# A change to a kernel

A Trainium2 kernel in raw Bass. Each change is traced through the code before it is run; then its result is given, and at the end why.

## The inputs

From the reference program:

~~~python
kernel_name = 'mk_adj_preln_d4_adj_r2_6e7de7'
~~~

The reference program's inputs, by name, type and shape:

~~~text
x: float32 [1354, 256]
adj: float32 [1354, 1354]
L0_gnn_t: float32 [1]
L0_gnn_weight: float32 [256, 256]
L1_gnn_W1: float32 [256, 64]
L1_gnn_W2: float32 [64, 64]
L1_gnn_W3: float32 [256, 64]
L1_gnn_U1: float32 [2, 256, 256]
L1_gnn_U2: float32 [2, 256, 256]
L1_gnn_U3: float32 [2, 256, 256]
L1_gnn_gamma: float32 [256]
L1_gnn_beta: float32 [256]
L2_gnn_Wq: float32 [256, 2048]
L2_gnn_Wk: float32 [256, 2048]
L2_gnn_Wv: float32 [256, 2048]
L2_gnn_Wout: float32 [2048, 256]
L3_gnn_W_sa: float32 [256, 256]
L3_gnn_a_sa: float32 [1, 512]
L3_gnn_W_gcnb: float32 [256, 256]
L3_gnn_b_gcnb: float32 [256]
L3_gnn_Wa: float32 [1, 512]
L3_gnn_ba: float32 [1]
L3_gnn_Wb: float32 [1, 512]
L3_gnn_bb: float32 [1]
~~~

## The kernel

This version passes the check below. Parts that the changes do not touch are left out, as marked.

~~~python
import numpy as np
import concourse.bass as bass
from concourse import mybir
from contextlib import ExitStack
N, D, HEADS, D_ATTN, STEPS = 1354, 256, 8, 64, 2
P = 128
T = -(-N // P)
KD = D // P
ROWS = [min(P, N - t * P) for t in range(T)]
BANK = 512
CHUNKS = [(c * BANK, min(BANK, N - c * BANK)) for c in range(-(-N // BANK))]
QUADS = [range(4 * b, min(4 * b + 4, T)) for b in range(len(CHUNKS))]
LN_EPS = 1e-5
P_NUC = 0.9
MASKED = -1e6
SPAN = float(np.log(N / (1 - P_NUC)) + 0.05)
SEARCH = 24
FAST = (9, 11)
HN = (N + HEADS - 2 + HEADS - 1) // HEADS
# ... lines 20 to 26 stand in the diff
def graph_layers(nc, x_in, adj, t_gate, W0, W1, W2, W3, U1, U2, U3, gamma, beta, Wq, Wk, Wv, Wout,
                 W_sa, a_sa, W_g, b_g, Wa, ba, Wb, bb, out):
    ctx = ExitStack()
    with ctx:
        def sb(name, cols):
            return ctx.enter_context(nc.sbuf_tensor(name, [P, cols], fp32))
        def sem(name):
            return ctx.enter_context(nc.semaphore(name))
        slot_a = sb("slot_a", T * N)
        slot_b = sb("slot_b", T * N)
        slot_x = sb("slot_x", T * D)
        slot_h = sb("slot_h", T * 257)
        slot_t = sb("slot_t", KD * N)
        slot_v = sb("slot_v", T * 260)
        slot_k = sb("slot_k", KD * PADDED)
        slot_p = sb("slot_p", 2 * T * P)
        slot_u = sb("slot_u", 12 * D)
        slot_w = sb("slot_w", 1024)
# ... lines 45 to 52 left out
        h = slot_h[:, 0:T * D].rearrange("p (t d) -> p t d", t=T)
        hT = slot_t[:, :].rearrange("p (k n) -> p k n", k=KD)
        v = slot_v[:, 0:T * D].rearrange("p (t d) -> p t d", t=T)
        pT = slot_p[:, :].rearrange("p (s k n) -> p s k n", s=2, k=T)
        rings = tmp[:, :].rearrange("p (r d) -> p r d", r=4)
        qwT = slot_k[0:D_ATTN, 0:N]
        kT1 = slot_k[0:D_ATTN, N:2 * N]
        q1T = slot_p[0:D_ATTN, 0:N]
        junk = slot_p[:, 0:N]
        junk_a = slot_p[:, N:2 * N]
        u1 = slot_u[:, 0:4 * D].rearrange("p (k s d) -> p k s d", k=KD, s=STEPS)
        u2 = slot_u[:, 4 * D:8 * D].rearrange("p (k s d) -> p k s d", k=KD, s=STEPS)
        u3 = slot_u[:, 8 * D:12 * D].rearrange("p (k s d) -> p k s d", k=KD, s=STEPS)
        w0 = slot_w[:, 0:2 * D].rearrange("p (k d) -> p k d", k=KD)
        w1 = slot_w[:, 512:640].rearrange("p (k d) -> p k d", k=KD)
        w3 = slot_w[:, 640:768].rearrange("p (k d) -> p k d", k=KD)
# ... lines 69 to 84 stand in the diff
        hs = slot_h[:, :].rearrange("p (t d) -> p t d", t=T)
        hg = slot_v[:, :].rearrange("p (t d) -> p t d", t=T)
        w_s = slot_u[:, N:N + 2 * 257].rearrange("p (k d) -> p k d", k=KD)
        w_c = slot_u[:, N + 514:N + 514 + 2 * 260].rearrange("p (k d) -> p k d", k=KD)
        left = slot_u[:, 0:N]
        z = slot_k[:, 0:2 * N].rearrange("p (s n) -> p s n", s=2)
        a_left = slot_w[:, 0:D]
        a_right = slot_w[:, D:2 * D]
        bg_b = slot_w[:, 2 * D:3 * D]
        dot_junk = slot_w[:, 3 * D:4 * D]
        w_rep = ab[:, 0:2 * P].rearrange("p (k d) -> p k d", k=KD)
        conv = slot_p[:, 0:T * D].rearrange("p (t d) -> p t d", t=T)
        at = [0]
        def table(cols):
            at[0] += cols
            return small[:, at[0] - cols:at[0]]
# ... lines 101 to 104 left out
        top, neg_top, total, goal, low, cand, mass, good = (table(T) for _ in range(8))
        kept, kept_inv, above, cut, quota, down_to = (table(T) for _ in range(6))
        top8, sum8 = (table(8 * T).rearrange("p (t s) -> p t s", t=T) for _ in range(2))
        ones_row, flags, flags_all = table(1), table(2), table(2)
        flags_int = table(2).bitcast(mybir.dt.int32)
        steps = table(SEARCH)
        step_now = table(1)
        ts, one_minus_ts = table(1), table(1)
        right, gate_a, gate_b, den = table(T), table(T), table(T), table(T)
        ba_b, bb_b, w_left = table(1), table(1), table(KD)
# ... lines 115 to 136 stand in the diff
        s_sup, s_sup_taken, s_mix0, s_x0 = (sem(n) for n in ("support", "support_taken", "layer0_product", "x0"))
        s_sums, s_inv, s_s_ready = (sem(n) for n in ("sums", "inv", "s_ready"))
        s_proj, s_proj_taken = sem("l1_proj"), sem("l1_proj_taken")
        s_logit, s_top, s_exp = sem("logits"), sem("top"), sem("exp")
        s_a_rows, s_kept_inv = sem("a_rows"), sem("kept_inv")
        s_a_tr, s_pt_act, s_pt_dve = sem("a_transposed"), sem("pT_act"), sem("pT_dve")
# ... lines 143 to 149 stand in the diff
        s_htr, s_hpt_act, s_hpt_dve = sem("head_tr"), sem("head_pT_act"), sem("head_pT_dve")
        s_hinv, s_pv, s_x_add = sem("head_inv"), sem("pv"), sem("x_added")
        s_unbias, s_l3w, s_l3proj, s_l3proj_taken = sem("unbiased"), sem("l3_w"), sem("l3_proj"), sem("l3_proj_taken")
        s_left, s_left_taken = sem("left"), sem("left_taken")
        s_z, s_e, s_edge = sem("z"), sem("edge_exp"), sem("edge")
        s_conv, s_conv_taken, s_gate = sem("conv"), sem("conv_taken"), sem("gate")
        s_gat, s_mixed, s_sig, s_done = sem("gat"), sem("mixed"), sem("sigmoid"), sem("done")
        s_dve, s_act_passed, s_pool = sem("dve_chain"), sem("act_passed"), sem("pool_chain")
        s_halve, s_cut, s_halve_on, s_cut_on, s_tied = (
            [sem(f"{n}_step{i}") for i in range(STEPS)] for n in ("halve", "cut", "halve_on", "cut_on", "tied"))
        s_flags, s_flags_all = sem("flags"), sem("flags_all")
        s_x_final, s_hg, s_dve_passed = sem("x_final"), sem("hg"), sem("dve_passed")
# ... lines 162 to 164 left out
        def col_tiles(w):
            return w.rearrange("(k p) d -> p k d", p=P)
        TL, RL = T - 1, ROWS[-1]
        DIFFUSED = 6 + 4 * T
# ... lines 169 to 176 left out
        def _(sp):
            sp.dma_start(x[:, 0:TL, :], rows_of(x_in, 0, TL)).then_inc(s_x_in, 16)
            sp.wait_ge(s_x_pad, 1)
            sp.dma_start(x[0:RL, TL, :], x_in[TL * P:N, :]).then_inc(s_x_in, 16)
            sp.dma_start(w0, col_tiles(W0)).then_inc(s_w_in, 16)
# ... lines 182 to 185 left out
            sp.dma_start(rows_b[0:RL, TL, :], adj[TL * P:N, :]).then_inc(s_adj_in[2], 16)
            sp.dma_start(ts, t_gate.partition_broadcast(P)).then_inc(s_w_in, 16)
            sp.dma_start(w1, col_tiles(W1)).then_inc(s_w_in, 16)
            sp.dma_start(w3, col_tiles(W3)).then_inc(s_w_in, 16)
            sp.dma_start(w2, W2).then_inc(s_w_in, 16)
            for u, src in ((u1, U1), (u2, U2), (u3, U3)):
                for s in range(STEPS):
                    sp.dma_start(u[:, :, s, :], col_tiles(src[s, :, :])).then_inc(s_u_in, 16)
# ... lines 194 to 196 left out
            sp.dma_start(rows_of(y_dram, 0, TL), x[:, 0:TL, :]).then_inc(s_x_out, 16)
            sp.dma_start(y_dram[TL * P:N, :], x[0:RL, TL, :]).then_inc(s_x_out, 16)
            sp.wait_ge(s_step, DIFFUSED)
            sp.dma_start(adjT[:, 0:TL, :], rows_of(adj, 0, TL)).then_inc(s_adj_again, 16)
            sp.dma_start(adjT[0:RL, TL, :], adj[TL * P:N, :]).then_inc(s_adj_again, 16)
            sp.wait_ge(s_x_out, 32)
            sp.wait_ge(s_step, DIFFUSED + T)
# ... lines 204 to 216 stand in the diff
            for j, (w, half) in enumerate(((Wa, 0), (Wb, 0), (Wa, 1), (Wb, 1))):
                src = w[0, half * D:(half + 1) * D].rearrange("(k p a) -> p k a", p=P, a=1)
                for kd in range(KD):
                    sp.dma_start(w_c[:, kd, D + j:D + j + 1], src[:, kd, :]).then_inc(s_l3_in, 16)
            sp.dma_start(a_left, a_sa[0, 0:D].partition_broadcast(P)).then_inc(s_l3_in, 16)
            sp.dma_start(a_right, a_sa[0, D:2 * D].partition_broadcast(P)).then_inc(s_l3_in, 16)
            sp.dma_start(bg_b, b_g.partition_broadcast(P)).then_inc(s_l3_in, 16)
            sp.dma_start(ba_b, ba.partition_broadcast(P)).then_inc(s_l3_in, 16)
            sp.dma_start(bb_b, bb.partition_broadcast(P)).then_inc(s_l3_in, 16)
            for t in range(T):
                sp.wait_ge(s_done, t + 1)
                sp.dma_start(out[t * P:t * P + ROWS[t], :], x[0:ROWS[t], t, :]).then_inc(s_out, 16)
            sp.wait_ge(s_out, 16 * T)
        @block.gpsimd
        def _(pool):
# ... lines 232 to 236 left out
            nc.gpsimd.memset(x[:, TL, :], 0.0).then_inc(s_x_pad, 1)
            link(nc.gpsimd.memset(ident[:, :], 0.0))
            nc.gpsimd.affine_select(out=ident[:, :], in_=ident[:, :], compare_op=ALU.not_equal, fill=1.0, base=0,
                                    pattern=[[-1, P]], channel_multiplier=1).then_inc(s_ident, 1)
# ... lines 241 to 246 left out
            def any_row(s):
                pool.wait_ge(s_flags, s + 1)
                nc.gpsimd.partition_all_reduce(flags_all, flags, P, bass.bass_isa.ReduceOp.max).then_inc(s_flags_all, 1)
            pool.wait_ge(s_x_out, 32)
            n = 0
            for stage in range(6):
                for t in range(T):
# ... lines 254 to 256 left out
                    nc.gpsimd.tensor_tensor(y[0:ROWS[t], t, :], (y if stage else h)[0:ROWS[t], t, :],
                                            rings[0:ROWS[t], n % 4, :], ALU.add).then_inc(s_y_add, 1)
# ... lines 259 to 261 left out
                if stage == 4:
                    pool.wait_ge(s_y_add, n)
                    pool.wait_ge(s_adj_again, 32)
                    for k in range(T):
                        r = ROWS[k]
                        for c, w in CHUNKS:
                            part = adjT[0:r, k, c:c + w]
# ... lines 269 to 272 left out
                    pool.sem_inc(s_bias, 1)
# ... lines 274 to 276 left out
            for t in range(T):
                nc.gpsimd.tensor_tensor(h[0:ROWS[t], t, :], h[0:ROWS[t], t, :], beta_b[0:ROWS[t], :],
                                        ALU.add).then_inc(s_y_add, 1)
            for t in range(T):
                r = ROWS[t]
                pool.wait_ge(s_sig, t + 1)
                nc.gpsimd.tensor_tensor(x[0:r, t, :], x[0:r, t, :], conv[0:r, t, :], ALU.add).then_inc(s_done, 1)
        @block.tensor
        def _(pe):
            def transpose_rows(q, src, ready, base):
                for b, quad in enumerate(QUADS):
                    pe.wait_ge(ready, base + quad[-1] + 1)
                    for kd in range(KD):
                        for i, t in enumerate(quad):
                            last = nc.tensor.transpose(bank(2 * b + kd)[:, i * P:i * P + ROWS[t]],
                                                       src[0:ROWS[t], t, kd * P:(kd + 1) * P],
# ... lines 293 to 300 stand in the diff
                                            start=(k == 0), stop=(k == T - 1))
                return last
            def times_hT(dst, w, t):
                for kd in range(KD):
                    last = nc.tensor.matmul(dst, hT[:, kd, t * P:t * P + ROWS[t]], w[:, kd, :],
                                            start=(kd == 0), stop=(kd == KD - 1))
                return last
# ... lines 308 to 311 left out
            for b, quad in enumerate(QUADS):
# ... lines 313 to 359 left out
            def step_done(last):
                last.then_inc(s_step, 1)
# ... lines 362 to 366 left out
            def attention_step(s, rhs):
                def product(t):
# ... lines 369 to 371 left out
                    dst = bank(step_bank(), D, ROWS[t])
# ... lines 373 to 376 left out
                for t in range(T):
                    pe.wait_ge(s_a_rows, T * s + t + 1)
                    for b, quad in enumerate(QUADS):
# ... lines 380 to 383 left out
                        last.then_inc(s_a_tr, 1)
# ... lines 385 to 390 left out
            for kd in range(KD):
                for c0, cw in CHUNKS:
                    dst = bank(step_bank(), cw)
                    for k in range(T):
                        last = nc.tensor.matmul(dst, h[0:ROWS[k], k, kd * P:(kd + 1) * P],
                                                adjT[0:ROWS[k], k, c0:c0 + cw], start=(k == 0), stop=(k == T - 1))
# ... lines 397 to 404 left out
                    step_done(times_adjT(bank(step_bank(), D, ROWS[t]), v, t))
            attention_step(0, h)
            transpose_rows(2, v, s_step_taken, DIFFUSED - 2 * T)
            wait_hT(2)
            for t in range(T):
                step_done(times_hT(bank(step_bank(), 2 * D, ROWS[t]), u3.rearrange("p k s d -> p k (s d)"), t))
            project_qk(1)
# ... lines 412 to 469 stand in the diff
                                last = nc.tensor.transpose(
                                    bank(3 + b)[0:ROWS[k], j * P:j * P + ROWS[i]],
                                    att[0:ROWS[i], i % 2, k * P:k * P + ROWS[k]], ident[0:ROWS[i], 0:ROWS[i]])
# ... lines 473 to 491 stand in the diff
            pe.wait_ge(s_x_add, 1 + HEADS * T)
            transpose_rows(4, h, s_h_rows, 3 * T)
            wait_hT(4)
            u = 0
            for b, quad in enumerate(QUADS):
                pe.wait_ge(s_unbias, quad[-1] + 1)
                for k in range(T):
                    if u >= 6:
                        pe.wait_ge(s_adjT_act if u % 2 == 0 else s_adjT_dve, (17 if u % 2 == 0 else 16) + (u - 6) // 2 + 1)
                    for i, t in enumerate(quad):
# ... lines 502 to 534 left out
        def _(act):
            def norm_rows(n):
# ... lines 537 to 541 left out
                for t in range(T):
                    nc.scalar.activation(h[:, t, :], x[:, t, :], ACT.Relu, bias=nmean[:, t:t + 1],
                                         scale=rstd[:, t:t + 1]).then_inc(s_h_rows, 1)
            def take_hT(q):
                for b, (c0, cw) in enumerate(CHUNKS):
                    act.wait_ge(s_tr, 6 * q + 2 * b + 2)
                    nc.scalar.activation(hT[:, 1, c0:c0 + cw], bank(2 * b + 1, cw), ACT.Copy).then_inc(s_hT_act, 1)
# ... lines 549 to 551 left out
            for b, (c0, cw) in enumerate(CHUNKS):
                for k in range(T):
                    if u % 2 == 0:
                        act.wait_ge(s_adj_tr, u + 1)
                        nc.scalar.activation(adjT[0:ROWS[k], k, c0:c0 + cw], bank(u % 8, cw, ROWS[k]),
                                             ACT.Copy).then_inc(s_adjT_act, 1)
                    u += 1
            for t in range(T):
                act.wait_ge(s_sup, t + 1)
                nc.scalar.activation(v[0:ROWS[t], t, :], bank(t % 8, D, ROWS[t]), ACT.Copy).then_inc(s_sup_taken, 1)
# ... lines 562 to 573 left out
            def take_qk(s):
                for first, dst in ((0, q1T), (3, kT1), (0, qwT)):
                    for c, (c0, cw) in enumerate(CHUNKS):
                        n = 9 * s + (0 if dst is q1T else 3 if dst is kT1 else 6) + c
                        act.wait_ge(s_proj, n + 1)
                        nc.scalar.activation(dst[:, c0:c0 + cw], bank(first + c, cw, D_ATTN),
                                             ACT.Copy).then_inc(s_proj_taken, 1)
# ... lines 581 to 588 left out
            parts = [0]
            def part(src, scale, r):
                if parts[0] >= 4:
                    act.wait_ge(s_y_add, parts[0] - 3)
                parts[0] += 1
                nc.scalar.activation(rings[0:r, (parts[0] - 1) % 4, :], src, ACT.Copy,
                                     scale=scale).then_inc(s_part, 1)
            def next_step():
                act.wait_ge(s_step, taken[0] + 1)
# ... lines 598 to 601 left out
            for kd in range(KD):
                for c0, cw in CHUNKS:
                    b = next_step()
                    nc.scalar.activation(hT[:, kd, c0:c0 + cw], bank(b, cw), ACT.Copy).then_inc(s_step_taken, 1)
            act.wait_ge(s_inv, 1)
            for inv in (row_inv, col_inv):
                for t in range(T):
# ... lines 609 to 611 left out
                    nc.scalar.activation(v[0:r, t, :], psum[0:r, b * BANK + D:b * BANK + 2 * D], ACT.Copy,
                                         scale=inv[0:r, t:t + 1]).then_inc(s_step_taken, 1)
# ... lines 614 to 617 left out
            def take_pT(s, t):
                i = T * s + t
                act.wait_ge(s_a_tr, 3 * i + 3)
# ... lines 621 to 626 left out
                nc.scalar.activation(pT[0:RL, t % 2, TL, 0:r], bank(b0 + 2)[0:RL, 2 * P:2 * P + r],
                                     ACT.Copy).then_inc(s_pt_act, 1)
            def attention(s):
                def product(t):
# ... lines 631 to 633 left out
                    if s == 0:
                        nc.scalar.activation(v[0:r, t, :], bank(b, D, r), ACT.Copy,
                                             scale=kept_inv[0:r, t:t + 1]).then_inc(s_step_taken, 1)
# ... lines 637 to 645 left out
            take_hT(2)
            for t in range(T):
                r = ROWS[t]
                b = next_step()
                part(bank(b, D, r), 1.0, r)
                nc.scalar.activation(v[0:r, t, :], psum[0:r, b * BANK + D:b * BANK + 2 * D],
                                     ACT.Copy).then_inc(s_step_taken, 1)
            take_qk(1)
            exps(1)
# ... lines 655 to 672 stand in the diff
                        act.wait_ge(s_neg, a * T + (t + 1))
                        nc.scalar.activation(att[0:r, t % 2, :], att[0:r, t % 2, :], ACT.Exp,
                                             bias=neg_top[0:r, t:t + 1],
                                             accum_out=total[0:r, t:t + 1]).then_inc(s_hexp, 1)
# ... lines 677 to 689 stand in the diff
            norm_rows(4)
            take_hT(4)
            u = 0
            for b, (c0, cw) in enumerate(CHUNKS):
                for k in range(T):
                    if u % 2 == 0:
                        act.wait_ge(s_adj_tr, 33 + u + 1)
                        nc.scalar.activation(adjT3[0:ROWS[k], k, c0:c0 + cw], bank(u % 6, cw, ROWS[k]),
                                             ACT.Copy).then_inc(s_adjT_act, 1)
                    u += 1
            for c, (c0, cw) in enumerate(CHUNKS):
                act.wait_ge(s_left, c + 1)
                nc.scalar.activation(left[:, c0:c0 + cw], bank(c, cw), ACT.Copy).then_inc(s_left_taken, 1)
            for t in range(T):
                act.wait_ge(s_l3proj, t + 1)
                r = ROWS[t]
                nc.scalar.activation(hg[0:r, t, :], bank((4, 6)[t % 2] + 1, 260, r), ACT.Copy).then_inc(s_hg, 1)
            for k in range(T):
                act.wait_ge(s_z, k + 1)
                nc.scalar.activation(edge[0:ROWS[k], k, :], z[0:ROWS[k], k % 2, :], ACT.Exp,
                                     scale=-1.0).then_inc(s_e, 1)
# ... lines 711 to 718 left out
        def _(dve):
# ... lines 720 to 724 left out
            def norm_stats(n, ready, count):
# ... lines 726 to 732 left out
                nc.vector.tensor_scalar(var_eps, mean_var[:, :, 1], LN_EPS, None, ALU.add).then_inc(s_ln_var, 1)
                dve.wait_ge(s_ln_std, n + 1)
                link(nc.vector.reciprocal(rstd, std))
                nc.vector.scalar_tensor_tensor(out=nmean, in0=mean_var[:, :, 0], scalar=-1.0, in1=rstd,
                                               op0=ALU.mult, op1=ALU.mult).then_inc(s_ln_coef, 1)
            def take_hT(q):
                for b, (c0, cw) in enumerate(CHUNKS):
                    dve.wait_ge(s_tr, 6 * q + 2 * b + 1)
                    nc.vector.tensor_copy(hT[:, 0, c0:c0 + cw], bank(2 * b, cw)).then_inc(s_hT_dve, 1)
# ... lines 742 to 744 left out
            for b, (c0, cw) in enumerate(CHUNKS):
                for k in range(T):
                    if u % 2:
                        dve.wait_ge(s_adj_tr, u + 1)
                        nc.vector.tensor_copy(adjT[0:ROWS[k], k, c0:c0 + cw],
                                              bank(u % 8, cw, ROWS[k])).then_inc(s_adjT_dve, 1)
# ... lines 751 to 759 left out
            for t in range(T):
                r = ROWS[t]
                dve.wait_ge(s_mix0, t + 1)
                nc.vector.scalar_tensor_tensor(out=x[0:r, t, :], in0=bank(t % 8, D, r), scalar=ts[0:r, :],
                                               in1=x[0:r, t, :], op0=ALU.mult, op1=ALU.add).then_inc(s_x0, 1)
# ... lines 765 to 771 left out
            for k in range(T):
                r = ROWS[k]
                dst = adjT[0:r, k, k * P:k * P + r]
# ... lines 775 to 777 left out
            def tops(s):
                for t in range(T):
# ... lines 780 to 783 left out
                    nc.vector.tensor_scalar(neg_top[0:r, t:t + 1], top[0:r, t:t + 1], -1.0, None,
                                            ALU.mult).then_inc(s_top, 1)
            def halve(s, first, count, done):
                with dve.Fori(0, count) as i:
                    base = i * (T + 5)
                    nc.vector.tensor_copy(step_now, steps[:, bass.ds(i + first, 1)]).then_inc(done, 1)
                    dve.wait_ge(done, base + 1)
                    nc.vector.scalar_tensor_tensor(out=cand, in0=low, scalar=step_now, in1=low,
                                                   op0=ALU.mult, op1=ALU.add).then_inc(done, 1)
                    dve.wait_ge(done, base + 2)
                    for t in range(T):
                        r = ROWS[t]
                        if t >= 2:
                            dve.wait_ge(done, base + (t + 1))
# ... lines 798 to 801 left out
                    dve.wait_ge(done, base + (T + 2))
# ... lines 803 to 807 left out
                    dve.wait_ge(done, base + (T + 5))
            def threshold(halvings, done):
# ... lines 810 to 816 left out
                for t in range(T):
                    r = ROWS[t]
                    part = (junk, junk_a)[t % 2]
# ... lines 820 to 880 left out
            def attention(s):
                def keep(t):
                    r = ROWS[t]
                    nc.vector.scalar_tensor_tensor(
                        out=rows_b[0:r, t, :], in0=rows_b[0:r, t, :], scalar=cut[0:r, t:t + 1], in1=rows_b[0:r, t, :],
                        op0=ALU.is_ge, op1=ALU.mult, accum_out=kept[0:r, t:t + 1]).then_inc(s_a_rows, 1)
# ... lines 887 to 889 left out
                for t in range(T):
# ... lines 891 to 895 left out
                    dve.wait_ge(s_a_tr, 3 * i + 2)
# ... lines 897 to 908 left out
            for t in range(T):
                last = nc.vector.tensor_scalar(x[:, t, :], x[:, t, :], rstd[:, t:t + 1], nmean[:, t:t + 1],
                                               ALU.mult, ALU.add)
            link(last)
            dve.wait_ge(s_gb_in, 32)
            for t in range(T):
                r = ROWS[t]
                last = nc.vector.tensor_tensor(x[0:r, t, :], x[0:r, t, :], gamma_b[0:r, :], ALU.mult)
            link(last)
            dve.wait_ge(s_y_add, 7 * T)
            for t in range(T):
# ... lines 920 to 936 stand in the diff
                        r = ROWS[i]
                        dve.wait_ge(s_hexp, a * T + (i + 1))
                        nc.vector.reciprocal(kept_inv[0:r, i:i + 1], total[0:r, i:i + 1]).then_inc(s_hinv, 1)
                        nc.vector.scalar_tensor_tensor(out=att[0:r, i % 2, :], in0=bias[0:r, i, :], scalar=MASKED / 2,
                                                       in1=att[0:r, i % 2, :], op0=ALU.is_gt,
                                                       op1=ALU.mult).then_inc(s_masked, 1)
                    if t < T:
                        r = ROWS[t]
                        own_wait(dve, s_qk, a * T + (t + 1), s_dve_passed)
                        nc.vector.tensor_tensor_reduce(out=att[0:r, t % 2, :], in0=psum[0:r, 0:N], in1=bias[0:r, t, :],
# ... lines 947 to 961 stand in the diff
                        dve.wait_ge(s_pv, a * T + (i + 1))
                        dve.wait_ge(s_hinv, a * T + (i + 1))
                        dve.wait_ge(s_x_add, a * T + (i + 1))
                        nc.vector.scalar_tensor_tensor(out=x[0:r, i, :], in0=bank(6 + i % 2, D, r),
# ... lines 966 to 971 stand in the diff
            norm_stats(4, s_x_add, 1 + HEADS * T)
            for t in range(T):
                nc.vector.scalar_tensor_tensor(out=bias[0:ROWS[t], t, :], in0=bias[0:ROWS[t], t, :], scalar=MASKED / 2,
                                               in1=bias[0:ROWS[t], t, :], op0=ALU.is_gt,
                                               op1=ALU.mult).then_inc(s_unbias, 1)
            take_hT(4)
            dve.wait_ge(s_l3_in, L3_LOADS)
            for kd in range(KD):
                for a_row, dst in ((a_left, w_left[:, kd:kd + 1]), (a_right, w_s[:, kd, D:D + 1])):
                    link(nc.vector.scalar_tensor_tensor(out=dot_junk, in0=w_s[:, kd, 0:D], scalar=1.0, in1=a_row,
                                                        op0=ALU.mult, op1=ALU.mult, accum_out=dst))
            for kd in range(KD):
                last = nc.vector.tensor_scalar(w_rep[:, kd, :], ident[:, :], 0.0, w_left[:, kd:kd + 1],
                                               ALU.mult, ALU.add)
            last.then_inc(s_l3w, 1)
            u = 0
            for b, (c0, cw) in enumerate(CHUNKS):
                for k in range(T):
                    if u % 2:
                        dve.wait_ge(s_adj_tr, 33 + u + 1)
                        nc.vector.tensor_copy(adjT3[0:ROWS[k], k, c0:c0 + cw],
                                              bank(u % 6, cw, ROWS[k])).then_inc(s_adjT_dve, 1)
# ... lines 994 to 1005 left out
            def mask_edge(k):
                r = ROWS[k]
                dve.wait_ge(s_e, k + 1)
                nc.vector.scalar_tensor_tensor(out=edge[0:r, k, :], in0=adjT3[0:r, k, :], scalar=0.0,
                                               in1=edge[0:r, k, :], op0=ALU.not_equal, op1=ALU.mult).then_inc(s_edge, 1)
            for k in range(T):
# ... lines 1012 to 1016 left out
                nc.vector.scalar_tensor_tensor(out=z[0:r, k % 2, :], in0=left[0:r, :], scalar=right[0:r, k:k + 1],
                                               in1=z[0:r, k % 2, :], op0=ALU.add, op1=ALU.max).then_inc(s_z, 1)
# ... lines 1019 to 1035 left out
            for t in range(T):
# ... lines 1037 to 1042 left out
                nc.vector.scalar_tensor_tensor(out=conv[0:r, t, :], in0=bank(2 + t % 2, D, r),
                                               scalar=den[0:r, t:t + 1], in1=conv[0:r, t, :],
                                               op0=ALU.mult, op1=ALU.add).then_inc(s_mixed, 1)
# ... lines 1046 to 1064 left out
~~~

## The check

Each version is built for the chip and then run in the instruction-level simulator with its race detector on. The run must end, and the outputs must be finite and agree with the reference within bounds. A version can fail by a data race, a semaphore race, a deadlock, NaN or inf, wrong values, a read of memory that it has not written, or a refusal by the build. The simulator fills memory that was never written with NaN and refuses most reads of bytes that still belong to an earlier tile.

## Change 1, to the kernel above

~~~diff
--- before.py
+++ after.py
@@ -20,7 +20,13 @@
 LEAD = 8
 PADDED = LEAD + HN * HEADS + 8
 CGROUPS = [range(0, 3), range(3, 6), range(6, 8)]
+HI, LO = 0, 1
+PASSES = ((HI, HI), (HI, LO), (LO, HI))
+W_SCALE = 64.0
+LOG_P_SCALE = float(np.log(1024.0))
+STAGE = HEADS * D
 fp32 = mybir.dt.float32
+fp16 = mybir.dt.float16
 ALU = mybir.AluOpType
 ACT = mybir.ActivationFunctionType
 AX_X = mybir.AxisListType.X
@@ -69,16 +75,21 @@
         w2 = slot_w[0:D_ATTN, 768:832]
         gamma_b = ab[:, 0:D]
         beta_b = ab[:, D:2 * D]
-        C2 = HEADS * D
-        wq = slot_b[:, 0:2 * C2].rearrange("p (k n) -> p k n", k=KD)
-        wk = slot_b[:, 2 * C2:4 * C2].rearrange("p (k n) -> p k n", k=KD)
-        wv = slot_b[:, 4 * C2:6 * C2].rearrange("p (k n) -> p k n", k=KD)
-        wout = slot_w[:, 0:2 * D].rearrange("p (k d) -> p k d", k=KD)
+        def parts(slot, cols, pattern, **sizes):
+            return slot[:, 0:cols].bitcast(fp16).rearrange(pattern, s=2, **sizes)
+        def weight(m):
+            return parts(slot_b[:, 2 * STAGE * m:2 * STAGE * (m + 1)], 2 * STAGE, "p (s k n) -> p s k n", k=KD)
+        wv, wk, wq = (weight(m) for m in range(3))
+        stage_in = (slot_u[:, 0:STAGE], slot_b[:, 6 * STAGE:7 * STAGE])
+        wout_in = slot_w[:, 0:2 * D].rearrange("p (k d) -> p k d", k=KD)
+        wout = parts(slot_w[:, 2 * D:4 * D], 2 * D, "p (s k d) -> p s k d", k=KD)
         bias = adjT
-        qT = slot_v[:, 0:KD * PADDED].rearrange("p (k n) -> p k n", k=KD)
+        hT2 = parts(slot_t, KD * N, "p (s k n) -> p s k n", k=KD)
+        qT = parts(slot_v, KD * PADDED, "p (s k n) -> p s k n", k=KD)
         vT = qT
-        kT = slot_k[:, :].rearrange("p (k n) -> p k n", k=KD)
-        vw = h
+        kT = parts(slot_k, KD * PADDED, "p (s k n) -> p s k n", k=KD)
+        vw = parts(slot_h, T * D, "p (s t d) -> p s t d", t=T)
+        pT2 = [parts(slot_p[:, i * T * P:(i + 1) * T * P], T * P, "p (s k n) -> p s k n", k=T) for i in range(2)]
         att = slot_u[:, 0:2 * N].rearrange("p (s n) -> p s n", s=2)
         edge = adjT
         adjT3 = rows_b
@@ -115,22 +126,29 @@
         psum = ctx.enter_context(nc.psum_tensor("psum", [P, 8 * BANK], fp32))
         def bank(b, w=BANK, rows=P):
             return psum[0:rows, b * BANK:b * BANK + w]
+        PT_PIECES = ((P, 0, 4), (P, 4, 8), (P, 8, T - 1), (ROWS[-1], T - 1, T))
+        UNSCALE = (1 / W_SCALE, 1 / W_SCALE, D ** -0.5 / W_SCALE)
+        def pt_bank(k0, k1, rows, r):
+            return bank(3 + k0 // 4)[0:rows, (k0 % 4) * P:(k0 % 4 + k1 - k0) * P].rearrange(
+                "p (k n) -> p k n", n=P)[:, :, 0:r]
         def own_wait(engine, signal, value, passed):
             engine.wait_ge(signal, value)
             engine.sem_inc(passed, 1)
         def head_bank(half, g, group):
             return psum[:, (3 * half + g) * BANK:(3 * half + g) * BANK + len(group) * HN].rearrange(
                 "p (c i) -> p c i", i=HN)
-        def head_cols(dst, half, b, group):
+        def head_cols(dst, part, half, b, group):
             start = b * -2 + (LEAD + group[0])
-            run = dst[:, half, bass.ds(start, HN * HEADS)].rearrange("p (i c) -> p c i", c=HEADS)
+            run = dst[:, part, half, bass.ds(start, HN * HEADS)].rearrange("p (i c) -> p c i", c=HEADS)
             return run[:, 0:len(group), :]
         y_dram = nc.dram_tensor("x_after_layer_0", (N, D), fp32, kind="Internal").ap()
         s_x_pad, s_x_in, s_w_in, s_ident, s_ones = (sem(n) for n in ("x_pad", "x_in", "w_in", "ident", "ones"))
         s_adj_in = [sem(f"adj_in{b}") for b in range(3)]
         s_u_in, s_gb_in, s_x_out, s_x_back, s_adj_again = (
             sem(n) for n in ("u_in", "gamma_beta_in", "x_spilled", "x_back", "adj_again"))
-        s_wqkv, s_wout, s_l3_in, s_out = (sem(n) for n in ("wqkv_in", "wout_in", "layer3_in", "out"))
+        s_stage = [sem("stage_in0"), sem("stage_in1")]
+        s_w_hi, s_w_lo, s_wout_hi, s_wout_lo = (sem(n) for n in ("w_hi", "w_lo", "wout_hi", "wout_lo"))
+        s_wout, s_l3_in, s_out = (sem(n) for n in ("wout_in", "layer3_in", "out"))
         s_ln_var, s_ln_std, s_ln_coef, s_h_rows = (sem(n) for n in ("ln_var", "ln_std", "ln_coef", "h_rows"))
         s_tr, s_hT_dve, s_hT_act = (sem(n) for n in ("transposed", "hT_dve", "hT_act"))
         s_adj_tr, s_adjT_dve, s_adjT_act = (sem(n) for n in ("adj_tr", "adjT_dve", "adjT_act"))
@@ -143,7 +161,7 @@
         s_step, s_step_taken = sem("l1_step"), sem("l1_step_taken")
         s_part, s_y_add = sem("y_part"), sem("y_added")
         s_bias = sem("bias")
-        s_hproj, s_hproj_dve, s_hproj_act = sem("head_proj"), sem("head_proj_dve"), sem("head_proj_act")
+        s_hproj, s_hproj_dve, s_hproj_act = sem("head_proj"), sem("head_proj_lo"), sem("head_proj_hi")
         s_vw, s_vw_act, s_vw_dve = sem("vw"), sem("vw_act"), sem("vw_dve")
         s_qk, s_biased, s_neg, s_hexp, s_masked = (
             sem(n) for n in ("qk", "biased", "neg_max", "head_exp", "masked"))
@@ -204,13 +222,18 @@
             sp.wait_ge(s_y_add, T)
             sp.dma_start(h[:, 0:TL, :], rows_of(y_dram, 0, TL)).then_inc(s_x_back, 16)
             sp.dma_start(h[0:RL, TL, :], y_dram[TL * P:N, :]).then_inc(s_x_back, 16)
-            sp.wait_ge(s_a_tr, 2 * 3 * T)
-            sp.dma_start(wv, col_tiles(Wv)).then_inc(s_wqkv, 16)
-            sp.dma_start(wk, col_tiles(Wk)).then_inc(s_wqkv, 16)
-            sp.dma_start(wq, col_tiles(Wq)).then_inc(s_wqkv, 16)
+            for u in range(6):
+                if u == 0:
+                    sp.wait_ge(s_step, DIFFUSED)
+                elif u == 1:
+                    sp.wait_ge(s_a_tr, 2 * 3 * T)
+                else:
+                    sp.wait_ge(s_w_lo, u - 1)
+                w = (Wv, Wk, Wq)[u // KD]
+                sp.dma_start(stage_in[u % 2], w[(u % KD) * P:(u % KD + 1) * P, :]).then_inc(s_stage[u % 2], 16)
             with sp.Fori(0, HEADS) as a:
-                sp.wait_ge(s_vw, a * T + 1)
-                sp.dma_start(wout, Wout[bass.ds(a * D, D), :].rearrange("(k p) d -> p k d", p=P)).then_inc(s_wout, 16)
+                sp.wait_ge(s_wout_lo, a + 1)
+                sp.dma_start(wout_in, Wout[bass.ds(a * D, D), :].rearrange("(k p) d -> p k d", p=P)).then_inc(s_wout, 16)
             sp.wait_ge(s_x_add, 1 + HEADS * T)
             sp.dma_start(w_s[:, :, 0:D], col_tiles(W_sa)).then_inc(s_l3_in, 16)
             sp.dma_start(w_c[:, :, 0:D], col_tiles(W_g)).then_inc(s_l3_in, 16)
@@ -293,8 +316,8 @@
                                                        ident[0:ROWS[t], 0:ROWS[t]])
                         last.then_inc(s_tr, 1)
             def wait_hT(q):
-                pe.wait_ge(s_hT_dve, 3 * (q + 1))
-                pe.wait_ge(s_hT_act, 3 * (q + 1))
+                pe.wait_ge(s_hT_dve, 3 * (q + 1) + (3 if q > 3 else 0))
+                pe.wait_ge(s_hT_act, 3 * (q + 1) + (3 if q > 3 else 0))
             def times_adjT(dst, rhs, t, lhs=adjT):
                 for k in range(T):
                     last = nc.tensor.matmul(dst, lhs[0:ROWS[k], k, t * P:t * P + ROWS[t]], rhs[0:ROWS[k], k, :],
@@ -412,58 +435,55 @@
             logits(1)
             attention_step(1, v)
             transpose_rows(3, h, s_h_rows, 2 * T)
-            wait_hT(3)
-            pe.wait_ge(s_wqkv, 16 * 3)
+            pe.wait_ge(s_hT_dve, 15)
             pe.wait_ge(s_bias, 1)
+            def split_product(dst, pieces, last_of=None):
+                for n, (lhs, rhs) in enumerate(pieces):
+                    for m, (pl, pr) in enumerate(PASSES):
+                        last = nc.tensor.matmul(dst, lhs(pl), rhs(pr), start=(n == 0 and m == 0),
+                                                stop=(n == len(pieces) - 1 and m == len(PASSES) - 1))
+                return last
             def head(a, base):
                 def project(which, w):
+                    pe.wait_ge(s_w_lo, KD * (which + 1))
                     for half in range(KD):
                         for g, group in enumerate(CGROUPS):
                             if which:
-                                pe.wait_ge(s_hproj_act if half else s_hproj_dve, a * 9 + (3 * (which - 1) + g + 1))
+                                pe.wait_ge(s_hproj_dve, a * 18 + (6 * (which - 1) + 3 * half + g + 1))
                             for i, c in enumerate(group):
-                                for kd in range(KD):
-                                    last = nc.tensor.matmul(
-                                        bank(3 * half + g)[:, i * HN:(i + 1) * HN],
-                                        w[:, kd, c * D + half * P:c * D + (half + 1) * P],
-                                        hT[:, kd, bass.ds(base, HN)], start=(kd == 0), stop=(kd == KD - 1))
+                                c0 = c * D + half * P
+                                last = split_product(
+                                    bank(3 * half + g)[:, i * HN:(i + 1) * HN],
+                                    [(lambda p, kd=kd: w[:, p, kd, c0:c0 + P],
+                                      lambda p, kd=kd: hT2[:, p, kd, bass.ds(base, HN)]) for kd in range(KD)])
                             last.then_inc(s_hproj, 1)
                 project(0, wv)
                 project(1, wk)
-                pe.wait_ge(s_hproj_dve, a * 9 + 3)
-                pe.wait_ge(s_hproj_act, a * 9 + 3)
-                pe.wait_ge(s_wout, a * 16 + 16)
+                pe.wait_ge(s_hproj_dve, a * 18 + 6)
+                pe.wait_ge(s_wout_lo, a + 2)
                 pe.wait_ge(s_x_add, a * T + 1)
                 for t in range(T):
                     if t >= 2:
-                        if t % 2:
-                            pe.wait_ge(s_vw_dve, a * 5 + (t - 1) // 2)
-                        else:
-                            pe.wait_ge(s_vw_act, a * 6 + t // 2)
-                    for kd in range(KD):
-                        last = nc.tensor.matmul(bank(6 + t % 2, D, ROWS[t]),
-                                                vT[:, kd, LEAD + t * P:LEAD + t * P + ROWS[t]], wout[:, kd, :],
-                                                start=(kd == 0), stop=(kd == KD - 1))
-                    last.then_inc(s_vw, 1)
+                        pe.wait_ge(s_vw_dve, a * T + (t - 1))
+                    split_product(bank(6 + t % 2, D, ROWS[t]),
+                                  [(lambda p, kd=kd: vT[:, p, kd, LEAD + t * P:LEAD + t * P + ROWS[t]],
+                                    lambda p, kd=kd: wout[:, p, kd, :]) for kd in range(KD)]).then_inc(s_vw, 1)
                 project(2, wq)
-                pe.wait_ge(s_hproj_dve, a * 9 + 9)
-                pe.wait_ge(s_hproj_act, a * 9 + 9)
+                pe.wait_ge(s_hproj_dve, a * 18 + 18)
                 for t in range(T + 2):
                     if t < T:
                         if t:
                             pe.wait_ge(s_biased, a * T + t)
                         for c, (c0, cw) in enumerate(CHUNKS):
-                            for kd in range(KD):
-                                last = nc.tensor.matmul(bank(c, cw, ROWS[t]),
-                                                        qT[:, kd, LEAD + t * P:LEAD + t * P + ROWS[t]],
-                                                        kT[:, kd, LEAD + c0:LEAD + c0 + cw],
-                                                        start=(kd == 0), stop=(kd == KD - 1))
+                            last = split_product(
+                                bank(c, cw, ROWS[t]),
+                                [(lambda p, kd=kd: qT[:, p, kd, LEAD + t * P:LEAD + t * P + ROWS[t]],
+                                  lambda p, kd=kd: kT[:, p, kd, LEAD + c0:LEAD + c0 + cw]) for kd in range(KD)])
                         last.then_inc(s_qk, 1)
                     if 1 <= t <= T:
                         i = t - 1
                         pe.wait_ge(s_masked, a * T + (i + 1))
                         if i:
-                            pe.wait_ge(s_hpt_act, a * T + i)
                             pe.wait_ge(s_hpt_dve, a * T + i)
                         for b, quad in enumerate(QUADS):
                             for j, k in enumerate(quad):
@@ -473,19 +493,14 @@
                             last.then_inc(s_htr, 1)
                     if t >= 2:
                         i = t - 2
-                        pe.wait_ge(s_hpt_act, a * T + (i + 1))
                         pe.wait_ge(s_hpt_dve, a * T + (i + 1))
                         if i == 0:
-                            pe.wait_ge(s_vw_act, a * 6 + 6)
-                            pe.wait_ge(s_vw_dve, a * 5 + 5)
+                            pe.wait_ge(s_vw_dve, a * T + T)
                         if i >= 2:
                             pe.wait_ge(s_x_add, a * T + i)
-                        for k in range(T):
-                            last = nc.tensor.matmul(bank(6 + i % 2, D, ROWS[i]),
-                                                    pT[0:ROWS[k], i % 2, k, 0:ROWS[i]], vw[0:ROWS[k], k, :],
-                                                    start=(k == 0), stop=(k == T - 1))
-                        last.then_inc(s_pv, 1)
-            pe.sem_inc(s_vw, 1)
+                        split_product(bank(6 + i % 2, D, ROWS[i]),
+                                      [(lambda p, k=k: pT2[i % 2][0:ROWS[k], p, k, 0:ROWS[i]],
+                                        lambda p, k=k: vw[0:ROWS[k], p, k, :]) for k in range(T)]).then_inc(s_pv, 1)
             with pe.Fori(0, 2) as g:
                 with pe.Fori(0, 4) as b:
                     head(g * 4 + b, g * 677 + b * 169)
@@ -655,18 +670,29 @@
             attention(1)
             norm_rows(2)
             norm_rows(3)
-            take_hT(3)
+            for b, (c0, cw) in enumerate(CHUNKS):
+                for kd in range(KD):
+                    act.wait_ge(s_tr, 6 * 3 + 2 * b + kd + 1)
+                    nc.scalar.activation(hT2[:, HI, kd, c0:c0 + cw], bank(2 * b + kd, cw),
+                                         ACT.Copy).then_inc(s_hT_act, 1)
+            for u in range(6):
+                act.wait_ge(s_stage[u % 2], 16 * (u // 2 + 1))
+                nc.scalar.activation((wv, wk, wq)[u // KD][:, HI, u % KD, :], stage_in[u % 2], ACT.Copy,
+                                     scale=W_SCALE).then_inc(s_w_hi, 1)
             def head(a, b):
+                act.wait_ge(s_wout, a * 16 + 16)
+                nc.scalar.activation(wout[:, HI, :, :], wout_in, ACT.Copy, scale=W_SCALE).then_inc(s_wout_hi, 1)
                 for which, dst in enumerate((vT, kT, qT)):
-                    for g, group in enumerate(CGROUPS):
-                        own_wait(act, s_hproj, a * 18 + (6 * which + 3 + g + 1), s_act_passed)
-                        nc.scalar.activation(head_cols(dst, 1, b, group), head_bank(1, g, group), ACT.Copy,
-                                             scale=1.0 / 16 if which == 2 else 1.0).then_inc(s_hproj_act, 1)
+                    for half in range(KD):
+                        for g, group in enumerate(CGROUPS):
+                            own_wait(act, s_hproj, a * 18 + (6 * which + 3 * half + g + 1), s_act_passed)
+                            nc.scalar.activation(head_cols(dst, HI, half, b, group), head_bank(half, g, group),
+                                                 ACT.Copy, scale=UNSCALE[which]).then_inc(s_hproj_act, 1)
                     if which == 1:
-                        for t in range(0, T, 2):
-                            act.wait_ge(s_vw, a * T + (t + 2))
-                            nc.scalar.activation(vw[0:ROWS[t], t, :], bank(6, D, ROWS[t]),
-                                                 ACT.Copy).then_inc(s_vw_act, 1)
+                        for t in range(T):
+                            act.wait_ge(s_vw, a * T + (t + 1))
+                            nc.scalar.activation(vw[0:ROWS[t], HI, t, :], bank(6 + t % 2, D, ROWS[t]),
+                                                 ACT.Copy, scale=1 / W_SCALE).then_inc(s_vw_act, 1)
                 for t in range(T + 1):
                     if t < T:
                         r = ROWS[t]
@@ -677,13 +703,11 @@
                     if t:
                         i = t - 1
                         r = ROWS[i]
-                        act.wait_ge(s_htr, a * (3 * T) + (3 * i + 3))
-                        nc.scalar.activation(pT[:, i % 2, 0:4, 0:r],
-                                             bank(3).rearrange("p (k n) -> p k n", n=P)[:, :, 0:r], ACT.Copy)
-                        nc.scalar.activation(pT[:, i % 2, 8:10, 0:r],
-                                             bank(5, 2 * P).rearrange("p (k n) -> p k n", n=P)[:, :, 0:r], ACT.Copy)
-                        nc.scalar.activation(pT[0:RL, i % 2, TL, 0:r], bank(5)[0:RL, 2 * P:2 * P + r],
-                                             ACT.Copy).then_inc(s_hpt_act, 1)
+                        for b_, (rows, k0, k1) in enumerate(PT_PIECES):
+                            if b_ < 3:
+                                act.wait_ge(s_htr, a * (3 * T) + (3 * i + b_ + 1))
+                            nc.scalar.activation(pT2[i % 2][0:rows, HI, k0:k1, 0:r], pt_bank(k0, k1, rows, r),
+                                                 ACT.Copy).then_inc(s_hpt_act, 1)
             with act.Fori(0, 2) as g:
                 with act.Fori(0, 4) as b:
                     head(g * 4 + b, b)
@@ -920,17 +944,36 @@
                 r = ROWS[t]
                 nc.vector.tensor_tensor(x[0:r, t, :], x[0:r, t, :], h[0:r, t, :], ALU.add).then_inc(s_x_final, 1)
             norm_stats(3, s_x_final, T)
-            take_hT(3)
+            for b, (c0, cw) in enumerate(CHUNKS):
+                for kd in range(KD):
+                    dve.wait_ge(s_hT_act, 9 + 2 * b + kd + 1)
+                    nc.vector.tensor_tensor(hT2[:, LO, kd, c0:c0 + cw], bank(2 * b + kd, cw),
+                                            hT2[:, HI, kd, c0:c0 + cw], ALU.subtract).then_inc(s_hT_dve, 1)
+            for u in range(6):
+                w = (wv, wk, wq)[u // KD]
+                dve.wait_ge(s_w_hi, u + 1)
+                nc.vector.scalar_tensor_tensor(out=w[:, LO, u % KD, :], in0=stage_in[u % 2], scalar=W_SCALE,
+                                               in1=w[:, HI, u % KD, :], op0=ALU.mult,
+                                               op1=ALU.subtract).then_inc(s_w_lo, 1)
             def head(a, b):
+                dve.wait_ge(s_wout_hi, a + 1)
+                nc.vector.scalar_tensor_tensor(out=wout[:, LO, :, :], in0=wout_in, scalar=W_SCALE,
+                                               in1=wout[:, HI, :, :], op0=ALU.mult,
+                                               op1=ALU.subtract).then_inc(s_wout_lo, 1)
                 for which, dst in enumerate((vT, kT, qT)):
-                    for g, group in enumerate(CGROUPS):
-                        dve.wait_ge(s_hproj, a * 18 + (6 * which + g + 1))
-                        nc.vector.tensor_scalar(head_cols(dst, 0, b, group), head_bank(0, g, group),
-                                                1.0 / 16 if which == 2 else 1.0, None, ALU.mult).then_inc(s_hproj_dve, 1)
+                    for half in range(KD):
+                        for g, group in enumerate(CGROUPS):
+                            dve.wait_ge(s_hproj_act, a * 18 + (6 * which + 3 * half + g + 1))
+                            nc.vector.scalar_tensor_tensor(
+                                out=head_cols(dst, LO, half, b, group), in0=head_bank(half, g, group),
+                                scalar=UNSCALE[which], in1=head_cols(dst, HI, half, b, group),
+                                op0=ALU.mult, op1=ALU.subtract).then_inc(s_hproj_dve, 1)
                     if which == 1:
-                        for t in range(1, T, 2):
-                            dve.wait_ge(s_vw, a * T + (t + 2))
-                            nc.vector.tensor_copy(vw[0:ROWS[t], t, :], bank(7, D, ROWS[t])).then_inc(s_vw_dve, 1)
+                        for t in range(T):
+                            dve.wait_ge(s_vw_act, a * T + (t + 1))
+                            nc.vector.scalar_tensor_tensor(
+                                out=vw[0:ROWS[t], LO, t, :], in0=bank(6 + t % 2, D, ROWS[t]), scalar=1 / W_SCALE,
+                                in1=vw[0:ROWS[t], HI, t, :], op0=ALU.mult, op1=ALU.subtract).then_inc(s_vw_dve, 1)
                 for t in range(T + 2):
                     if 1 <= t <= T:
                         i = t - 1
@@ -947,15 +990,18 @@
                                                        scale=1.0, scalar=-3.0e38, op0=ALU.add, op1=ALU.max,
                                                        accum_out=top[0:r, t:t + 1]).then_inc(s_biased, 1)
                         dve.wait_ge(s_biased, a * T + (t + 1))
-                        nc.vector.tensor_scalar(neg_top[0:r, t:t + 1], top[0:r, t:t + 1], -1.0, None,
-                                                ALU.mult).then_inc(s_neg, 1)
+                        nc.vector.tensor_scalar(neg_top[0:r, t:t + 1], top[0:r, t:t + 1], -1.0, LOG_P_SCALE,
+                                                ALU.mult, ALU.add).then_inc(s_neg, 1)
                     if 1 <= t <= T:
                         i = t - 1
                         r = ROWS[i]
-                        dve.wait_ge(s_htr, a * (3 * T) + (3 * i + 2))
-                        nc.vector.tensor_copy(pT[:, i % 2, 4:8, 0:r],
-                                              bank(4).rearrange("p (k n) -> p k n", n=P)[:, :, 0:r]
-                                              ).then_inc(s_hpt_dve, 1)
+                        for b_, (rows, k0, k1) in enumerate(PT_PIECES):
+                            if b_ < 3:
+                                dve.wait_ge(s_hpt_act, a * (4 * T) + (4 * i + (1, 2, 4)[b_]))
+                            last = nc.vector.tensor_tensor(
+                                pT2[i % 2][0:rows, LO, k0:k1, 0:r], pt_bank(k0, k1, rows, r),
+                                pT2[i % 2][0:rows, HI, k0:k1, 0:r], ALU.subtract)
+                        last.then_inc(s_hpt_dve, 1)
                     if t >= 2:
                         i = t - 2
                         r = ROWS[i]
@@ -966,6 +1012,7 @@
                                                        scalar=kept_inv[0:r, i:i + 1], in1=x[0:r, i, :],
                                                        op0=ALU.mult, op1=ALU.add).then_inc(s_x_add, 1)
             dve.sem_inc(s_x_add, 1)
+            dve.sem_inc(s_wout_lo, 1)
             with dve.Fori(0, 2) as g:
                 with dve.Fori(0, 4) as b:
                     head(g * 4 + b, b)
~~~

### Trace

1. The hunks in order.
   - Constants: HI/LO, three PASSES, W_SCALE 64, log 1024, STAGE 2048, fp16.
   - Views: fp16 hi/lo pairs over slot_b (weights), slot_w (wout), slot_t (hT2), slot_v (qT/vT), slot_k (kT), slot_h (vw) and slot_p (pT2). Staging sits in slot_u and slot_b.
   - Helpers: pt_bank, PT_PIECES, UNSCALE, and head_cols with a part index. Semaphores: s_stage, s_w_hi/lo and s_wout_hi/lo are added, s_wqkv is removed.
   - SP: six staged loads, and Wout loads gated by s_wout_lo.
   - PE: wait_hT offset, split_product, waits moved onto the DVE counters, `pe.sem_inc(s_vw, 1)` removed.
   - ACT writes HI parts. DVE writes LO parts, adds the log-1024 bias and does `dve.sem_inc(s_wout_lo, 1)`.

2. Sizes. T=11, the last tile has 74 rows, HN=170, PADDED=1376. Each weight takes 4096 fp32 columns, or 8192 fp16 = 2·2·2048. Three end at 12288, and stage_in[1] is 12288:14336 inside slot_b's 14894. stage_in[0] is 0:2048 of 3072. wout is 512:1024, giving 1024 fp16 = 2·2·256. hT2 has 5416 = 2·2·1354, qT uses 2752 of 2860, vw 2816 of 2827, and each pT2 1408 columns = 2·11·128 fp16. No slot grows, and everything fits.

3. Can the first staged load hit live data? u=0 writes slot_u 0:2048, where u1 and u2 live, after `sp.wait_ge(s_step, DIFFUSED)`, DIFFUSED=50. The printed tail uses u3 (2048:3072) afterwards, untouched. The count 6+4T covers the diffusion products, with `step_done` on the matmuls. Lines 45 to 52 hide some aliases, but no printed line gives slot_u another user then. u=1 waits s_a_tr 66, when all rows_b transposes are complete.

4. Staging reuse. u=2 waits s_w_lo 1, u=3 waits 2, u=5 waits 4; each means the previous user of that half was read by DVE. DVE had waited s_w_hi, so ACT's read is over too. s_stage[0] reaches 16, 32, 48 one DMA at a time, so no count is filled by another transfer. ACT's first write over rows_b comes after its take_pT waits, up to s_a_tr 3·21+3=66. DVE later writes att over slot_u only after its own sixth LO, with u=4 consumed.

5. hT2. Previous s_hT_act is 9; ACT adds 6 to give 15. DVE waits 10..15, reads bank 2b+kd after ACT has left it, and adds 6. PE waits 15, so banks 0 to 5 are free. For q=4 the wait is 15+3=18, and 15+3 is reached. ACT may read the next bank while DVE reads the previous one; those banks differ.

6. Wout cycle: is there a deadlock now that the s_vw increment is gone? DVE's pre-loop increment makes s_wout_lo 1; SP a=0 waits 1, loads, and s_wout is 16. ACT writes HI, DVE writes LO, making it 2, and PE waits a+2=2. SP a=1 waits 2. At a=7: SP 8, PE 9, and the final count is 9. HI for head a+1 overwrites wout after ACT saw s_vw a·11+11, so the PE reads are complete, and PE itself had waited for LO. s_vw now starts at 0, and ACT waits a·T+t+1, matching.

7. Projection. s_hproj rises 18 per head. ACT waits 6·which+3·half+g+1 and DVE waits the same number on s_hproj_act. PE, for which≥1, waits 6(which−1)+3half+g+1 on the DVE count, so bank 3half+g has been left by both readers. For a=0, which=1, half=0, g=0 that is 1; for which=2, half=1, g=2 it is 12. The final wait is 18. For a=7 the last value is 144. Columns: b=3 starts at 2 and ends at 1362 = LEAD+1354, exactly the last column read; group 2 at b=0 starts at 14 and its slice ends at 1374, under 1376.

8. vT and qT share slot_v. Can ACT write qT while a vT reader remains? PE issues project(2) after the vw matmuls, and the Trainium skill's tensor engine page says matmuls complete in program order. ACT waits s_hproj from project(2), so those reads are over. DVE's reads of vT HI ended before s_hproj_dve 6, which PE waited for.

9. vw banks 6 and 7. PE t=2 waits s_vw_dve a·T+1, t=10 waits 9. DVE waits s_vw_act t+1 before reading the bank. The first PV waits a·T+11. At head start s_x_add a·T+1 includes the extra one, so the preceding head's adds are complete. No two engines use one of these banks unordered here.

10. pT2. ACT adds 4 per tile: pieces 0 and 1 in banks 3 and 4, pieces 2 and 3 both in bank 5. DVE waits 4i+1, 4i+2, 4i+4, so bank 5 is entered only after ACT's second piece in it. The next head starts at a·44, matching 4·T. `last.then_inc(s_hpt_dve, 1)` is on the fourth DVE op; do the first three count as finished? VectorE is described as strict FIFO, and the increment sits on the last engine instruction, after the others. PE transposes for tile i wait a·T+i, and PV waits a·T+i+1. Slot reuse: ACT tile i waits s_htr from transposes issued after PV i−2. For i=10, 74 columns are written and read; k=10 has 74 rows on both sides.

11. Cyclic waits in the t loop. At t=1: PE issues logits 1 after s_biased 1, then waits s_masked 1, which DVE gives before waiting for s_qk 2. DVE then gives s_neg 2; ACT does exp 1, then HI of tile 0 from s_htr; DVE then does LO of tile 0. At t=2 PE needs hpt_dve 1, already due. At t=12 PE does PV 10 with hpt_dve 11, given at DVE t=11. No cycle. att[t%2] is rewritten by DVE after s_qk t+1, and the transposes of t−2 came earlier on PE.

12. Operands and values. DVE takes one PSUM input and one fp16 SBUF input, all starting at partition 0. fp16 goes only to SBUF, so the PSUM narrow-write rule in the Trainium skill's PSUM page is untouched. Both matmul sides are fp16. Odd dynamic bases are 2-byte aligned. Lambdas run immediately, so c0, i and t are current. The scales cancel: 64 by 1/64 for v, k and vw, 1/16/64 for q, and 1024 appears in both numerator and `total`. HI peaks at about 1024, and the dropped lo·lo term is near 2^-22 relative. Each group's `start` clears bits, but groups in one bank follow one another whole.

13. s_act_passed now rises 18 per head; no printed line waits on it. After the loop, slot_w and slot_u are reloaded after s_x_add 89, past every PE reader.

14. No fault stands. The riskiest new access is DVE's LO subtraction over PSUM and the ACT-written HI half; `dve.wait_ge(s_hpt_act, ...(1, 2, 4)[b_])` closes it for the transposes and the matching s_hproj_act wait for the projections. Residual doubt lies in hidden aliases of slot_u and in builder acceptance of two dynamic operands in one DVE instruction. The forecast is a pass.

Verdict before the run: it passes the check (chance of passing: 80 in 100).

### Result

The version passed the check.

## Why change 1 passed

A near version failed with a data race:

~~~text
PsumBankConflict: PSUM bank conflict (core 0): DVE READ(psum) and the earlier Activation READ(psum) both use PSUM bank 5, partitions 0-31, and nothing orders them: the earlier instruction is Activation instruction #366 and engine DVE is only synchronized with Activation instructions through #365.
Prior Instruction I-4764 : ACT Activation out=[dt.float16@slot_p_set+1280:[[5632, 74], [1, 128]]] in=[dt.float32@psum_set+2816:[[4096, 74], [1, 128]], 0, 1, 0] func=ActivationFunctionType.Copy  update:S[head_pT_act]++1
[cut]
~~~

From that version to this one:

~~~diff
--- before.py
+++ after.py
@@ -997,5 +997,6 @@
                         r = ROWS[i]
                         for b_, (rows, k0, k1) in enumerate(PT_PIECES):
-                            dve.wait_ge(s_hpt_act, a * (4 * T) + (4 * i + b_ + 1))
+                            if b_ < 3:
+                                dve.wait_ge(s_hpt_act, a * (4 * T) + (4 * i + (1, 2, 4)[b_]))
                             last = nc.vector.tensor_tensor(
                                 pT2[i % 2][0:rows, LO, k0:k1, 0:r], pt_bank(k0, k1, rows, r),
~~~

The easiest place to break is the probability split through PSUM. ACT writes the HI part of each transposed tile from banks 3 to 5, and DVE then reads the same banks to form LO. `PT_PIECES` has four pieces but only three banks: `pt_bank` uses `3 + k0 // 4`, so k0=8 and k0=10 both fall in bank 5. ACT increments `s_hpt_act` once per piece, four per tile.

DVE waits for `4 * i + (1, 2, 4)[b_]`. It therefore enters bank 5 only after ACT's second read there has completed, and its fourth piece needs no further wait.

The near version waited for `4 * i + b_ + 1`, which is 4i+3 at the third piece. That orders DVE behind ACT's k0=8 piece but not behind the k0=10 piece. The message matches: instruction #366 reads psum at 2816 = 5·512+256 with 74 partitions and writes offset 1280 = 10·128, the last piece. DVE was synchronized only through #365. The DVE instruction is cut off; it is likely the k 8:10 subtraction.

The deciding rule is in the message and in the Trainium skill's PSUM page: two engines must not touch one bank and quadrant together, even when both read and the columns differ. Data order alone would have accepted 4i+3.

The trace in hindsight. The forecast was right. Step 10 decided it: it placed pieces 2 and 3 both in bank 5 and recounted the waits as 4i+1, 4i+2, 4i+4; the 4i+4 at the third piece is what the near version lacked. No step that the verdict rests on is false, but step 12 is too broad in one sentence: the DVE instructions that form the LO parts of the weights and of `wout` read `stage_in` or `wout_in` and the HI half, so both of their tensor inputs are in SBUF and none is in PSUM. Both start at partition 0, so nothing breaks. Step 13 (no printed wait on `s_act_passed`) and the hidden aliases in step 3 rested on left-out lines. The pass settles step 14's two doubts for this build and simulator: the slot_u aliases and the DVE instruction with two dynamic operands. No run on a chip is shown.

To carry over. When two engines both read PSUM in pieces, map each piece to its bank and make the second engine wait for the first engine's last access to that bank, not merely for the piece whose data it needs.
